# A change to a kernel

A Trainium2 kernel in Tile for eight cores. Each change is traced through the code before it is run; then its result is given, and at the end why.

## The inputs

From the reference program:

~~~python
kernel_name = 'mk_flamingo_gated_d1_seqx_r8_c4bdaf'
~~~

The reference program's inputs, by name, type and shape, before any split over the cores:

~~~text
x: bfloat16 [64, 64, 128]
ctx_1024: bfloat16 [64, 64, 128]
g_xattn: bfloat16 [1]
g_ffn: bfloat16 [1]
L0_ffn_shared_w1: bfloat16 [512, 128]
L0_ffn_shared_w2: bfloat16 [128, 512]
L0_ffn_experts_w1: bfloat16 [8, 512, 128]
L0_ffn_experts_w2: bfloat16 [8, 128, 512]
L0_ffn_gate_w: bfloat16 [8, 128]
~~~

## The kernel

This version passes the check below.

~~~python
import concourse.bass as bass
import concourse.tile as tile
from concourse import mybir
from concourse.replica_groups import get_dma_mask_from_physical, logical_to_physical_core_id
from concourse.libnrt import PhysicalAddress
F32 = mybir.dt.float32
BF16 = mybir.dt.bfloat16
ALU = mybir.AluOpType
ACT = mybir.ActivationFunctionType
ENG = mybir.EngineType
P = 128
TOK = 512
GROUPS = ((0, 1), (P, 2), (3 * P, 1))
NG = len(GROUPS)
NE = 8
NX = NE + 1
QUAD = 4
HID = 512
NJ = HID // P
LAG = 3
EPS = 1e-5
BATCH = 64
def input_shard_spec():
    return {
        "x": (("core_a", "core_b", "hbm"), None, None),
        "ctx_1024": (("core_a", "core_b", "hbm"), None, None),
        "L0_ffn_experts_w1": (("core_b", "hbm"), None, None),
        "L0_ffn_experts_w2": (("core_b", "hbm"), None, None),
    }
def place(k, ab):
    return 1 + ab if k == 0 else 3 + (QUAD - 1) * ab + k - 1
COLUMN = {place(k, ab): 2 * k + ab for k in range(QUAD) for ab in range(2)}
def kernel(tc, ins, outs):
    nc = tc.nc
    with (
        tc.sbuf_pool(name="const", bufs=1) as const,
        tc.sbuf_pool(name="work", bufs=1) as work,
        tc.sbuf_pool(name="hp", bufs=4) as hp,
        tc.psum_pool(name="pup", bufs=4) as pup,
        tc.psum_pool(name="pdn", bufs=2) as pdn,
        tc.psum_pool(name="ptr", bufs=2) as ptr,
    ):
        wT = [const.tile([P, 2, NJ, P], BF16, name=f"wT{e}") for e in range(NX)]
        recv = [work.tile([P, 8, nb, P], BF16, name=f"recv{g}") for g, (_, nb) in enumerate(GROUPS)]
        res = [work.tile([P, nb, P], BF16, name=f"res{g}") for g, (_, nb) in enumerate(GROUPS)]
        with tc.collective(replica_groups=[list(range(8))],
                           shared_outs=[r[:] for r in recv] + [w[:] for w in wT[3:]],
                           sems=2 * NG + 2 * QUAD) as cc:
            with tc.manual_schedule(engines={ENG.PE, ENG.Activation, ENG.DVE, ENG.Pool, ENG.SP}):
                body(tc, nc, cc, ins, outs[0], const, work, hp, pup, pdn, ptr, wT, recv, res)
def body(tc, nc, cc, ins, out, const, work, hp, pup, pdn, ptr, wT, recv, res):
    def tokens(name, g):
        lo, nb = GROUPS[g]
        return ins[name].rearrange("b s d -> (b s) d")[lo:lo + nb * P].rearrange("(p b) d -> p b d", b=nb)
    xt = [work.tile([P, nb, P], BF16, name=f"xt{g}") for g, (_, nb) in enumerate(GROUPS)]
    kt = [work.tile([P, nb, P], BF16, name=f"kt{g}") for g, (_, nb) in enumerate(GROUPS)]
    w1 = [const.tile([P, NJ, P], BF16, name=f"w1_{e}") for e in range(3)]
    w2 = [const.tile([P, HID], BF16, name=f"w2_{e}") for e in range(3)]
    gx = const.tile([P, 1], BF16, name="gx")
    gf = const.tile([P, 1], BF16, name="gf")
    gwt = const.tile([NE, P], BF16, name="gwt")
    ew1 = ins["L0_ffn_experts_w1"].rearrange("e (p j) d -> e p j d", j=NJ)
    ew2 = ins["L0_ffn_experts_w2"]
    nc.sync.dma_start(out=xt[0][:], in_=tokens("x", 0))
    nc.scalar.dma_start(out=kt[0][:], in_=tokens("ctx_1024", 0))
    nc.scalar.dma_start(out=kt[1][:], in_=tokens("ctx_1024", 1))
    nc.scalar.dma_start(out=xt[1][:], in_=tokens("x", 1))
    nc.sync.dma_start(out=w1[1][:], in_=ew1[0])
    nc.sync.dma_start(out=w1[0][:], in_=ins["L0_ffn_shared_w1"].rearrange("(p j) d -> p j d", j=NJ))
    nc.sync.dma_start(out=w2[1][:], in_=ew2[0])
    nc.sync.dma_start(out=w2[0][:], in_=ins["L0_ffn_shared_w2"][:, :])
    nc.sync.dma_start(out=gwt[:], in_=ins["L0_ffn_gate_w"][:, :])
    nc.sync.dma_start(out=w1[2][:], in_=ew1[1])
    nc.sync.dma_start(out=w2[2][:], in_=ew2[1])
    nc.sync.dma_start(out=gf[:], in_=ins["g_ffn"][:].partition_broadcast(P))
    nc.sync.dma_start(out=xt[2][:], in_=tokens("x", 2))
    nc.sync.dma_start(out=kt[2][:], in_=tokens("ctx_1024", 2))
    ident = const.tile([P, P], BF16, name="ident")
    perm = const.tile([NE, NE], BF16, name="perm")
    perms = const.tile([NE, 2 * NE], BF16, name="perms")
    mhalf = const.tile([P, 2], F32, name="mhalf")
    tg = const.tile([P, 4], F32, name="tg")
    masks = {nb: const.tile([P, nb, nb, P], F32, name=f"mask{nb}") for nb in (1, 2)}
    zero = const.tile([P, P], BF16, name="zero")
    nc.vector.memset(ident[:], 0.0)
    nc.vector.memset(zero[:], 0.0)
    nc.gpsimd.affine_select(out=ident[:], in_=ident[:], compare_op=ALU.not_equal, fill=1.0,
                            base=0, pattern=[[-1, P]], channel_multiplier=1)
    nc.vector.memset(mhalf[:], -0.5)
    for nb in (1, 2):
        m, n = masks[nb], BATCH // nb
        nc.vector.memset(m[:], 0.0)
        for k in range(P // n):
            nc.vector.memset(m[k * n:k * n + n, :, :, k * n:k * n + n], 1.0)
    def triangle(nb):
        m = masks[nb]
        for b, c in ((0, slice(0, nb)), (1, slice(1, 2)), (1, slice(0, 1))):
            n = c.stop - c.start
            if b < nb:
                nc.gpsimd.affine_select(out=m[:, b, c], in_=m[:, b, c],
                                        compare_op=ALU.is_gt if (b, c.start) == (1, 0) else ALU.is_ge, fill=0.0,
                                        base=0, pattern=([[0, n]] if n > 1 else []) + [[1, P]],
                                        channel_multiplier=-1)
    triangle(1)
    nc.gpsimd.dma_start(out=gx[:], in_=ins["g_xattn"][:].partition_broadcast(P))
    nc.scalar.preload_act_table(ACT.Silu)
    st = {}
    both = lambda f: [f(g, nb) for g, (_, nb) in enumerate(GROUPS)]
    kT = both(lambda g, nb: work.tile([P, nb, P], BF16, name=f"kT{g}"))
    q = both(lambda g, nb: work.tile([P, nb, P], BF16, name=f"q{g}"))
    pT = both(lambda g, nb: work.tile([P, nb, nb, P], BF16, name=f"pT{g}"))
    x1 = both(lambda g, nb: work.tile([P, nb, P], F32, name=f"x1_{g}"))
    xn = both(lambda g, nb: work.tile([P, nb, P], BF16, name=f"xn{g}"))
    xT = both(lambda g, nb: work.tile([P, nb, P], BF16, name=f"xT{g}"))
    acc = both(lambda g, nb: work.tile([P, nb, P], F32, name=f"acc{g}"))
    gates = both(lambda g, nb: work.tile([P, nb, NE], F32, name=f"gates{g}"))
    tiles = lambda g: range(GROUPS[g][1])
    sps, aps, gtmp = {}, {}, {}
    def copy(eng, dst, src):
        (eng.copy if eng is nc.scalar else eng.tensor_copy)(dst, src)
    def stats(src, g, tag):
        nb = GROUPS[g][1]
        s6 = work.tile([P, nb, 6], F32, name=f"s6{tag}{g}")
        mv = work.tile([P, nb, 2], F32, name=f"mv{tag}{g}")
        rs = work.tile([P, nb], F32, name=f"rs{tag}{g}")
        for b in tiles(g):
            nc.vector.bn_stats(s6[:, b], src[:, b])
        for b in tiles(g):
            nc.vector.bn_aggr(mv[:, b], s6[:, b])
        nc.vector.tensor_scalar(rs[:], mv[:, :, 1], EPS, None, ALU.add)
        nc.gpsimd.tensor_tensor(rs[:], rs[:], mhalf[:, 0:nb], ALU.pow)
        st[tag, g] = mv, rs
    def norm(dst, src, g, tag, eng):
        mv, rs = st[tag, g]
        for b in tiles(g):
            eng.tensor_scalar(dst[:, b], src[:, b], mv[:, b, 0:1], rs[:, b:b + 1], ALU.subtract, ALU.mult)
    def warm(n):
        wps = pdn.tile([P, P], F32, name="dps")
        for _ in range(n):
            nc.tensor.matmul(wps[:], lhsT=zero[:], rhs=zero[:], start=True, stop=True)
    def prep(e, which, eng):
        tps = ptr.tile([P, NJ, P], BF16, name="tps")
        src = w1[e] if which == 0 else w2[e].rearrange("d (p j) -> d j p", j=NJ)
        for j in range(NJ):
            nc.tensor.transpose(tps[:, j], src[:, j], ident[:])
        copy(eng, wT[e][:, which], tps[:])
    def keys(g, eng):
        kps = ptr.tile([P, GROUPS[g][1], P], BF16, name="tps")
        for b in tiles(g):
            nc.tensor.transpose(kps[:, b], kt[g][:, b], ident[:])
        copy(eng, kT[g][:], kps[:])
    def scores(g):
        nb = GROUPS[g][1]
        sps[g] = pup.tile([P, nb, nb, P], F32, name="ups")
        for b in tiles(g):
            nc.tensor.matmul(sps[g][:, b], lhsT=kT[g][:, b], rhs=kT[g][:], start=True, stop=True)
    def masked(g):
        nc.vector.tensor_tensor(pT[g][:], sps[g][:], masks[GROUPS[g][1]][:], ALU.mult)
    def attend(g):
        aps[g] = ptr.tile([P, GROUPS[g][1], P], F32, name="tps")
        for c in tiles(g):
            nc.tensor.matmul(aps[g][:, c], lhsT=ident[:], rhs=q[g][:, c], start=True, stop=False)
            for b in tiles(g):
                nc.tensor.matmul(aps[g][:, c], lhsT=pT[g][:, b, c], rhs=q[g][:, b],
                                 start=False, stop=(b == GROUPS[g][1] - 1))
    def residual(g):
        nc.vector.scalar_tensor_tensor(x1[g][:], aps[g][:], tg[:, 0:1], xt[g][:], ALU.mult, ALU.add)
    def transposed(g, eng):
        xps = ptr.tile([P, GROUPS[g][1], P], BF16, name="tps")
        for b in tiles(g):
            nc.tensor.transpose(xps[:, b], xn[g][:, b], ident[:])
        copy(eng, xT[g][:], xps[:])
    def gate_rows():
        gps = ptr.tile([P, NE], F32, name="tps")
        nc.tensor.matmul(gps[:], lhsT=gwt[:], rhs=perm[:], start=True, stop=True)
        gwT = const.tile([P, NE], BF16, name="gwT")
        nc.scalar.copy(gwT[:], gps[:])
        return gwT
    def top2(g):
        nb = GROUPS[g][1]
        lps = ptr.tile([P, nb, NE], F32, name="tps")
        for b in tiles(g):
            nc.tensor.matmul(lps[:, b], lhsT=xT[g][:, b], rhs=rows[0][:], start=True, stop=True)
        lg = work.tile([P, nb, NE], F32, name=f"lg{g}")
        m8 = work.tile([P, nb, 8], F32, name=f"m8{g}")
        df = work.tile([P, nb, 1], F32, name=f"df{g}")
        th = work.tile([P, nb, 1], F32, name=f"th{g}")
        nc.vector.tensor_copy(lg[:], lps[:])
        for b in tiles(g):
            nc.vector.max(m8[:, b], lg[:, b])
        nc.vector.tensor_tensor(df[:], m8[:, :, 0:1], m8[:, :, 1:2], ALU.subtract)
        nc.scalar.activation(th[:], df[:], ACT.Tanh, scale=0.5)
        gtmp[g] = lg, m8, th
    def softmax2(g):
        lg, m8, th = gtmp[g]
        nb = GROUPS[g][1]
        ga = work.tile([P, nb, 1], F32, name=f"ga{g}")
        gb = work.tile([P, nb, 1], F32, name=f"gb{g}")
        t1 = work.tile([P, nb, NE], F32, name=f"t1{g}")
        t2 = work.tile([P, nb, NE], F32, name=f"t2{g}")
        v = nc.vector
        v.tensor_scalar(ga[:], th[:], tg[:, 1:2], None, ALU.mult)
        v.tensor_scalar(gb[:], th[:], tg[:, 3:4], tg[:, 2:3], ALU.mult, ALU.add)
        for b in tiles(g):
            v.tensor_scalar(t1[:, b], lg[:, b], m8[:, b, 0:1], ga[:, b], ALU.is_ge, ALU.mult)
            v.tensor_scalar(t2[:, b], lg[:, b], m8[:, b, 1:2], gb[:, b], ALU.is_ge, ALU.mult)
        v.tensor_tensor(gates[g][:], t1[:], t2[:], ALU.add)
    def share(ab):
        for arm in tc.SwitchCoreId([ENG.Pool], n=128):
            rank = arm.logical % 8
            me = rank % QUAD
            phys = lambda r: logical_to_physical_core_id(arm.logical - rank + r)
            if ab == 0:
                nc.gpsimd.tensor_copy(perm[:], perms[:, 2 * me:2 * me + NE])
            for k in range(1, QUAD):
                there = phys(rank - me + (me - k) % QUAD)
                to = PhysicalAddress.from_phys(there, node_id=arm.node_id_4)
                cc.remote_dma(wT[place(k, ab)][:], wT[place(0, ab)][:], remote_sem=cc.sems[QUAD * ab + k],
                              pid=to.pnc, routing_id=to.rid,
                              dma_engine_mask=get_dma_mask_from_physical(phys(rank), there))
            for k in range(1, QUAD):
                mask = get_dma_mask_from_physical(phys(rank - me + (me + k) % QUAD), phys(rank))
                cc.wait_inc(cc.sems[QUAD * ab + k], bin(mask).count("1"), acquire=[wT[place(k, ab)][:]])
    warm(20)
    stats(xt[0], 0, "a")
    triangle(2)
    for k in range(2):
        nc.gpsimd.tensor_copy(perms[:, k * NE:(k + 1) * NE], ident[0:NE, 0:NE])
    keys(0, nc.vector)
    warm(4)
    scores(0)
    norm(q[0], xt[0], 0, "a", nc.vector)
    prep(1, 0, nc.scalar)
    nc.scalar.activation(tg[:, 0:1], gx[:], ACT.Tanh)
    masked(0)
    attend(0)
    residual(0)
    prep(0, 0, nc.scalar)
    prep(1, 1, nc.scalar)
    prep(0, 1, nc.scalar)
    stats(x1[0], 0, "b")
    keys(1, nc.scalar)
    stats(xt[1], 1, "a")
    share(0)
    norm(xn[0], x1[0], 0, "b", nc.vector)
    prep(2, 0, nc.scalar)
    scores(1)
    transposed(0, nc.vector)
    prep(2, 1, nc.scalar)
    share(1)
    norm(q[1], xt[1], 1, "a", nc.vector)
    masked(1)
    nc.scalar.activation(tg[:, 1:2], gf[:], ACT.Tanh)
    nc.vector.tensor_scalar(tg[:, 2:3], tg[:, 1:2], 0.5, None, ALU.mult)
    nc.vector.tensor_scalar(tg[:, 3:4], tg[:, 1:2], -0.5, None, ALU.mult)
    steps = []
    for g, (_, nb) in enumerate(GROUPS):
        steps += [(g, e, s) for e in range(NX) for s in range(nb)]
    first = [steps.index((g, 0, 0)) for g in range(NG)]
    hid, dps, rows = {}, {}, []
    def up(k):
        g, e, s = steps[k]
        nb = GROUPS[g][1]
        js = NJ // nb
        ups = pup.tile([P, js, nb * P], F32, name="ups")
        for j in range(js):
            nc.tensor.matmul(ups[:, j], lhsT=wT[e][:, 0, s * js + j], rhs=xT[g][:], start=True, stop=True)
        hid[k] = hp.tile([P, js, nb, P], BF16, name="hid")
        nc.scalar.activation(hid[k][:], ups[:], ACT.Silu)
    def down(k):
        g, e, s = steps[k]
        nb = GROUPS[g][1]
        js = NJ // nb
        if s == 0:
            dps[g, e] = [pdn.tile([P, nb, P], F32, name="dps")]
        d = dps[g, e][0]
        for b in tiles(g):
            for j in range(js):
                nc.tensor.matmul(d[:, b], lhsT=hid[k][:, j, b], rhs=wT[e][:, 1, s * js + j],
                                 start=(s == 0 and j == 0 and b == 0), stop=(s == nb - 1 and j == js - 1),
                                 skip_group_check=True)
        if s == nb - 1:
            for b in tiles(g):
                gate = tg[:, 1:2] if e == 0 else gates[g][:, b, COLUMN[e]:COLUMN[e] + 1]
                nc.vector.scalar_tensor_tensor(
                    (res if e == NX - 1 else acc)[g][:, b], d[:, b], gate,
                    (x1 if e == 0 else acc)[g][:, b], ALU.mult, ALU.add)
    def gated(g):
        top2(g)
        softmax2(g)
    hooks = {
        2: [lambda: rows.append(gate_rows()), lambda: gated(0)],
        3: [lambda: attend(1), lambda: residual(1)],
        4: [lambda: stats(x1[1], 1, "b"), lambda: norm(xn[1], x1[1], 1, "b", nc.vector)],
        8: [lambda: transposed(1, nc.scalar)],
        10: [lambda: gated(1)],
        11: [lambda: keys(2, nc.scalar), lambda: stats(xt[2], 2, "a")],
        12: [lambda: scores(2)],
        13: [lambda: norm(q[2], xt[2], 2, "a", nc.vector), lambda: masked(2)],
        15: [lambda: attend(2), lambda: residual(2)],
        16: [lambda: stats(x1[2], 2, "b")],
        18: [lambda: norm(xn[2], x1[2], 2, "b", nc.vector)],
        20: [lambda: transposed(2, nc.scalar)],
        23: [lambda: gated(2)],
    }
    for k in range(len(steps) + LAG):
        for f in hooks.get(k, ()):
            f()
        if k < len(steps):
            up(k)
        if k >= LAG:
            down(k - LAG)
            for g in range(NG):
                if k - LAG + 1 == (first[g + 1] if g + 1 < NG else len(steps)):
                    gather(tc, nc, cc, out, recv, res, g)
def gather(tc, nc, cc, out, recv, res, g):
    near, far = cc.sems[2 * QUAD + 2 * g:2 * QUAD + 2 * g + 2]
    lo, nb = GROUPS[g]
    ov = out.rearrange("b s d -> (b s) d").rearrange("(r t) d -> r t d", t=TOK)[:, lo:lo + nb * P]
    ov = ov.rearrange("r (p b) d -> p r b d", b=nb)
    for arm in tc.SwitchCoreId([ENG.Pool, ENG.SP], n=128):
        rank = arm.logical % 8
        phys = [logical_to_physical_core_id(arm.logical - rank + r) for r in range(8)]
        engines = [0] + [get_dma_mask_from_physical(phys[r], phys[0]) for r in range(1, 8)]
        count = [bin(m).count("1") for m in engines]
        if rank == 0:
            cc.wait_entry_barrier(synchronizes=[recv[g][:]])
            nc.sync.dma_start(out=ov[:, 0], in_=res[g][:])
            cc.wait_inc(near, sum(count[1:4]), acquire=[recv[g][:, 1:4]])
            cc.wait_inc(far, sum(count[4:8]), acquire=[recv[g][:, 4:8]])
            nc.sync.dma_start(out=ov[:, 1:4], in_=recv[g][:, 1:4])
            nc.sync.dma_start(out=ov[:, 4:8], in_=recv[g][:, 4:8])
        else:
            root = PhysicalAddress.from_phys(phys[0], node_id=arm.node_id_4)
            cc.remote_dma(recv[g][:, rank], res[g][:], remote_sem=near if rank < 4 else far, pid=root.pnc,
                          routing_id=root.rid, dma_engine_mask=engines[rank])
~~~

## The check

Each version is built for the chip and then run in the instruction-level simulator with its race detector on. The run must end, and the outputs must be finite and agree with the reference within bounds. A version can fail by a data race, a semaphore race, a deadlock, NaN or inf, wrong values, a read of memory that it has not written, or a refusal by the build. The simulator fills memory that was never written with NaN and refuses most reads of bytes that still belong to an earlier tile. Tile gives a tile its slot at its first write; tiles of one tag take their slots in the order in which the code first writes them, while other ready work may be reordered; a deadlock over slots is found when the kernel is built. The race detector takes semaphore waits and drains, with what follows from them, as order. Queue order serves between TensorE's matmuls and transposes, except in the row-tile case below; on another engine it does not order a compute instruction's write after an earlier compute instruction's read, whatever the distance. It also counts as data races, when nothing orders them, two engines on one PSUM bank and 32-partition quadrant, reads included; two matmuls from different row tiles of one tiling mode into one bank and quadrant; and two Pool instructions in which different Q7 cores both read or both write the same 16 partitions, the cores being counted from each operand's start partition. A wait on an engine's compute instruction covers its earlier compute instructions. Most reads of SBUF or PSUM bytes last written under another tensor's name are refused, padding included.

## Change 1, to the kernel above

~~~diff
--- before.py
+++ after.py
@@ -37,8 +37,8 @@
         tc.sbuf_pool(name="work", bufs=1) as work,
         tc.sbuf_pool(name="hp", bufs=4) as hp,
         tc.psum_pool(name="pup", bufs=4) as pup,
-        tc.psum_pool(name="pdn", bufs=2) as pdn,
-        tc.psum_pool(name="ptr", bufs=2) as ptr,
+        tc.psum_pool(name="pdn", bufs=3) as pdn,
+        tc.psum_pool(name="ptr", bufs=1) as ptr,
     ):
         wT = [const.tile([P, 2, NJ, P], BF16, name=f"wT{e}") for e in range(NX)]
         recv = [work.tile([P, 8, nb, P], BF16, name=f"recv{g}") for g, (_, nb) in enumerate(GROUPS)]
@@ -139,7 +139,7 @@
         for _ in range(n):
             nc.tensor.matmul(wps[:], lhsT=zero[:], rhs=zero[:], start=True, stop=True)
     def prep(e, which, eng):
-        tps = ptr.tile([P, NJ, P], BF16, name="tps")
+        tps = pup.tile([P, NJ, P], BF16, name="ups")
         src = w1[e] if which == 0 else w2[e].rearrange("d (p j) -> d j p", j=NJ)
         for j in range(NJ):
             nc.tensor.transpose(tps[:, j], src[:, j], ident[:])
@@ -157,7 +157,7 @@
     def masked(g):
         nc.vector.tensor_tensor(pT[g][:], sps[g][:], masks[GROUPS[g][1]][:], ALU.mult)
     def attend(g):
-        aps[g] = ptr.tile([P, GROUPS[g][1], P], F32, name="tps")
+        aps[g] = pdn.tile([P, GROUPS[g][1], P], F32, name="dps")
         for c in tiles(g):
             nc.tensor.matmul(aps[g][:, c], lhsT=ident[:], rhs=q[g][:, c], start=True, stop=False)
             for b in tiles(g):
@@ -228,28 +228,26 @@
         nc.gpsimd.tensor_copy(perms[:, k * NE:(k + 1) * NE], ident[0:NE, 0:NE])
     keys(0, nc.vector)
     warm(4)
+    nc.scalar.activation(tg[:, 0:1], gx[:], ACT.Tanh)
     scores(0)
     norm(q[0], xt[0], 0, "a", nc.vector)
     prep(1, 0, nc.scalar)
-    nc.scalar.activation(tg[:, 0:1], gx[:], ACT.Tanh)
     masked(0)
     attend(0)
     residual(0)
     prep(0, 0, nc.scalar)
     prep(1, 1, nc.scalar)
-    prep(0, 1, nc.scalar)
     stats(x1[0], 0, "b")
-    keys(1, nc.scalar)
+    keys(1, nc.vector)
+    prep(0, 1, nc.vector)
+    scores(1)
+    prep(2, 0, nc.scalar)
     stats(xt[1], 1, "a")
     share(0)
     norm(xn[0], x1[0], 0, "b", nc.vector)
-    prep(2, 0, nc.scalar)
-    scores(1)
+    prep(2, 1, nc.scalar)
     transposed(0, nc.vector)
-    prep(2, 1, nc.scalar)
     share(1)
-    norm(q[1], xt[1], 1, "a", nc.vector)
-    masked(1)
     nc.scalar.activation(tg[:, 1:2], gf[:], ACT.Tanh)
     nc.vector.tensor_scalar(tg[:, 2:3], tg[:, 1:2], 0.5, None, ALU.mult)
     nc.vector.tensor_scalar(tg[:, 3:4], tg[:, 1:2], -0.5, None, ALU.mult)
@@ -289,19 +287,24 @@
         top2(g)
         softmax2(g)
     hooks = {
-        2: [lambda: rows.append(gate_rows()), lambda: gated(0)],
+        1: [lambda: rows.append(gate_rows()), lambda: norm(q[1], xt[1], 1, "a", nc.vector), lambda: masked(1)],
+        2: [lambda: top2(0)],
         3: [lambda: attend(1), lambda: residual(1)],
-        4: [lambda: stats(x1[1], 1, "b"), lambda: norm(xn[1], x1[1], 1, "b", nc.vector)],
-        8: [lambda: transposed(1, nc.scalar)],
-        10: [lambda: gated(1)],
-        11: [lambda: keys(2, nc.scalar), lambda: stats(xt[2], 2, "a")],
-        12: [lambda: scores(2)],
-        13: [lambda: norm(q[2], xt[2], 2, "a", nc.vector), lambda: masked(2)],
-        15: [lambda: attend(2), lambda: residual(2)],
-        16: [lambda: stats(x1[2], 2, "b")],
-        18: [lambda: norm(xn[2], x1[2], 2, "b", nc.vector)],
-        20: [lambda: transposed(2, nc.scalar)],
-        23: [lambda: gated(2)],
+        4: [lambda: stats(x1[1], 1, "b")],
+        5: [lambda: softmax2(0)],
+        8: [lambda: norm(xn[1], x1[1], 1, "b", nc.vector)],
+        9: [lambda: transposed(1, nc.scalar)],
+        10: [lambda: top2(1)],
+        11: [lambda: softmax2(1), lambda: keys(2, nc.scalar)],
+        12: [lambda: stats(xt[2], 2, "a"), lambda: scores(2)],
+        14: [lambda: norm(q[2], xt[2], 2, "a", nc.vector), lambda: masked(2)],
+        15: [lambda: attend(2)],
+        16: [lambda: residual(2)],
+        17: [lambda: stats(x1[2], 2, "b")],
+        20: [lambda: norm(xn[2], x1[2], 2, "b", nc.vector)],
+        22: [lambda: transposed(2, nc.scalar)],
+        24: [lambda: top2(2)],
+        26: [lambda: softmax2(2)],
     }
     for k in range(len(steps) + LAG):
         for f in hooks.get(k, ()):
~~~

### Trace

1. The diff, hunk by hunk.
 - Pools: `pdn` goes from 2 to 3 bufs and `ptr` from 2 to 1; `pup` stays at 4.
 - `prep`: its bf16 tile moves from tag `tps` to `pup` tag `ups`.
 - `attend`: `aps` moves from `tps` to `pdn` tag `dps`.
 - Prologue: the Tanh into `tg[:, 0:1]` moves before `scores(0)`. `keys(1)` and `prep(0, 1)` copy on DVE. `scores(1)` and `prep(2, 0)` come before `share(0)`, and `prep(2, 1)` before `transposed(0)`. `norm(q[1])` and `masked(1)` leave.
 - Hooks: `gate_rows`, `norm(q[1])` and `masked(1)` are at 1. `gated(g)` is split into `top2` at 2, 10, 24 and `softmax2` at 5, 11, 26. The other group 1 and group 2 work shifts.

2. Does PSUM still fit? The pools sum to 4 + 3 + 1 = 8 banks, and PSUM has 8 banks of 2 KiB per partition. The largest `ups` tile is `[P, js, nb * P]` F32: 4·128·4 = 2048 bytes for nb=1 and 2·256·4 = 2048 for nb=2. The `prep` tile is 4·128·2 = 1024 bytes. `aps` is at most 2·128·4 = 1024. Each stays in one bank.

3. Can the single `tps` slot jam? Its users in order are `keys(0)`, `keys(1)`, `transposed(0)`, `gate_rows`, `top2(0)`, `transposed(1)`, `top2(1)`, `keys(2)`, `transposed(2)`, `top2(2)`. Each function has its own evacuation: `copy(eng, ...)`, `nc.scalar.copy(gwT[:], gps[:])` or `nc.vector.tensor_copy(lg[:], lps[:])`. No tile of the tag outlives its function, so each next first write follows a release already issued.

4. Can `ups` jam? `sps[1]` is written by `scores(1)` and released by `masked(1)` in hook 1. Between them come `prep(2, 0)`, `prep(2, 1)` and `up(0)`: four tiles, four slots. The first two preps are released by ACT copies and `up(0)` by its Silu, none of which waits on `masked(1)`. `sps[2]` lives from hook 12 to hook 14, with `up(12)` and `up(13)` between. There is room.

5. Can `dps` jam? In hook 3 `aps[1]` is released by `residual(1)` before `down(0)`. In hook 15 `aps[2]` lives to hook 16, beside `down(12)`, the second half of group 1 e=1, whose tile was written at k=14. Two are live, and three slots exist.

6. Do the shared banks upset accumulation? In `attend`, each c begins with `start=True`, and c=0 is complete before c=1 clears the bank bits. In `down`, only the first matmul has start, and the clear bits make b=1 overwrite, as the Trainium skill's PSUM page describes for `first_mm`. Transposes into `ups` never accumulate, and every `up` matmul has `start=True`. Nothing leaks from one use to the next.

7. Are the moved prologue operands written first? `tg[:, 0:1]` is written from `gx`, loaded by the Pool DMA earlier, and read in `residual(0)` later. `keys(1)` writes `kT[1]` before `scores(1)`. `prep(0, 1, nc.vector)` is a PSUM to SBUF `tensor_copy`, legal on DVE. `share(0)` sends `wT[1]`, filled by `prep(1, 0)` and `prep(1, 1)` earlier; `share(1)` sends `wT[2]`, filled by both `prep(2, ...)` calls above it.

8. Could the Pool waits in `share` block their own suppliers across cores? The pow of `stats(x1[0])` and of `stats(xt[1])` is on Pool before `share(0)`. The `wT[2]` preps need only PE and ACT work issued before `gate_rows`, which is the first PE consumer of `perm`. No loop closes here.

9. Does `norm(q[1])` in hook 1 have its inputs? `st["a", 1]` is set by `stats(xt[1], 1, "a")` in the prologue. `masked(1)` then writes `pT[1]`, and `attend(1)` follows in hook 3. In order.

10. Is `gates` written before `down` reads it, now that `softmax2(0)` is at 5? The steps of group 0 have nb=1, so `steps[k]` is (0, k, 0) for k = 0 to 8. `LAG = 3` is unchanged, and the loop runs hooks, then `up(k)`, then `down(k - LAG)`.
 - k=3: `down(0)`, e=0, gate `tg[:, 1:2]`, written in the prologue.
 - k=4: hook 4 is only `stats(x1[1], 1, "b")`. Then `down(1)` has e=1, s=0, s == nb − 1, so DVE issues `scalar_tensor_tensor` with gate `gates[g][:, b, COLUMN[e]:COLUMN[e] + 1]`. `place(0, 0)` is 1, so `COLUMN[1]` is 0, and the operand is `gates[0][:, 0, 0:1]`.
 - k=5: hook 5 runs `softmax2(0)`, whose last line `v.tensor_tensor(gates[g][:], t1[:], t2[:], ALU.add)` is the only write of `gates[0]`.

11. Does any other line write `gates[0]` earlier? `top2(0)` in hook 2 writes `lg`, `m8`, `df` and `th` only. The tile itself is declared by `work.tile([P, nb, NE], F32, name=f"gates{g}")` without a memset. The read at k=4 therefore precedes the first write in the code. In the version before, `gated(0)` in hook 2 ran `softmax2(0)` two trips before that read. Dependency tracking cannot mend this: it follows the code's order and would make the later write wait for the read. Since a tile has its slot only from its first write, the read names bytes that hold nothing of this tile.

12. Do the other two groups have the same fault? Group 1 starts at step 9, and (1, 1, 1) is step 12, evacuated at k=15; `softmax2(1)` is at 11. Group 2 starts at step 27, and (2, 1, 0) is step 28, evacuated at k=31; `softmax2(2)` is at 26. Both are in time. `transposed(1)` at 9 runs before `up(9)` and `transposed(2)` at 22 before `up(27)`. `norm(xn[1])` at 8 and `norm(xn[2])` at 20 precede their transposes.

13. Weighing. Slots, banks, shares and moved operands hold. One fault is certain on every schedule and every core: `down(1)` at k=4 reads `gates[0]` one trip before `softmax2(0)` first writes it. If those bytes were let through they would be NaN and spread into `acc[0]`, but the read itself is met first. The forecast is a failure by a read of memory never written.

Verdict before the run: it reads memory that it has not written, or goes out of bounds (chance of passing: 2 in 100).

### Result

The version read memory that it had not written, or went out of bounds.

~~~text
concourse.bass_interp.WorkerFailure: Worker process crashed during simulation: 1 (exit code 1), 2 (exit code 1), 3 (exit code 1), 4 (exit code 1), 5 (exit code 1), 6 (exit code 1), 7 (exit code 1), 8 (exit code 1)
Worker 1 raised RuntimeError: Attempt to read data for sbuf tensor gates0_207 (id: 65) accessed memory that's uninitialized
(The other workers' errors are in this exception's `raised`, and on stderr.)
~~~

## Trying a fix

Steps 10 and 11 found this fault. Worker 1's `gates0_207` is the `gates0` tile that `down(1)` reads at k=4, while `softmax2(0)` waits for hook 5. The write must precede that `down`; hook 4 supplies this and keeps the split from `top2(0)`.

~~~diff
--- before.py
+++ after.py
@@ -291,6 +291,5 @@
         2: [lambda: top2(0)],
         3: [lambda: attend(1), lambda: residual(1)],
-        4: [lambda: stats(x1[1], 1, "b")],
-        5: [lambda: softmax2(0)],
+        4: [lambda: stats(x1[1], 1, "b"), lambda: softmax2(0)],
         8: [lambda: norm(xn[1], x1[1], 1, "b", nc.vector)],
         9: [lambda: transposed(1, nc.scalar)],
~~~

Hooks run before `down(k - LAG)`, so `gates[0]` is now written before its first reader, and `top2(0)` at 2 has already supplied `lg`, `m8` and `th`. The move allocates no PSUM tile, so the 4 + 3 + 1 banks and slot releases stay as traced. Groups 1 and 2 write their gates in time. The remaining risk is a race hidden by the early stop; none appears on recount. Chance of passing: 92 in 100.

The patched version passed the check.

The pass confirms that `gates[0]` is now written before `down(1)` reads it, and that no second fault was hidden in the simulator; the patched version was not run on a chip. It gives up one trip of the delay of `softmax2(0)` and keeps the split from `top2(0)`. The change's other hunks passed together, so none is proven alone.

## Why change 1 failed

The rule that decides is that Tile's dependencies follow the code's order, so a later write cannot feed an earlier read. It applies here through the loop, which runs hooks before `down(k - LAG)`.

A chip (not run) would be harmed too: by the code, the contribution of slot e=1 (the core's own first expert) in group 0 would be scaled by whatever those bytes held.

The trace in hindsight. The forecast was right, and steps 10 and 11 decided it. Step 1 is false where it says "The other group 1 and group 2 work shifts": `attend(1)` and `residual(1)` stay at 3, `stats(x1[1], 1, "b")` at 4, `keys(2, nc.scalar)` at 11, `scores(2)` at 12 and `attend(2)` at 15. Step 11 is false in the word "only": `top2(0)` also writes the PSUM tile `lps`, which does not touch the argument about `gates[0]`. Step 8 is false where it says "The `wT[2]` preps need only PE and ACT work": `scores(1)` stands ahead of them on PE and reads `kT[1]`, copied by `keys(1, nc.vector)`. That DVE work is also issued before `share(0)`, so the step's conclusion stands. Its premise of Pool waits in `share` is false too as far as `cc.wait_inc` is meant: as called there it only announces the count and holds no engine, and this core's later accesses of the acquired `wT` tiles wait for it. Recounted and correct: eight banks, four `ups` tiles, steps 12 and 28 evacuated at k=15 and k=31. The patched version, which differs from the failing one only in the trip of `softmax2(0)`, settles the doubts about slots, shared banks and moved operands for the simulator, not for a chip.

To carry over. When a hook in a software-pipelined loop is split or moved to a later trip, compute the trip of the first consumer, here step index plus `LAG` for a read in `down` and the step index for one in `up`. Where hooks run first in a trip, as here, check that the hook with the write it needs runs no later than that trip.
